# A change to a kernel

A Trainium2 kernel in raw Bass. Each change is traced through the code before it is run; then its result is given, and at the end why.

## The inputs

From the reference program:

~~~python
kernel_name = 'mk_adaln_ffn_d1_seqx_r2_1dd338'
~~~

The reference program's inputs, by name, type and shape:

~~~text
x: float32 [4, 1024, 512]
cond_512: float32 [4, 256]
L0_cond_W: float32 [1536, 512]
L0_cond_b: float32 [512]
L0_ffn_w1: float32 [2048, 512]
L0_ffn_b1: float32 [2048]
L0_ffn_w2: float32 [512, 2048]
L0_ffn_b2: float32 [512]
~~~

## The kernel

This version passes the check below. Parts that the changes do not touch are left out, as marked.

~~~python
from contextlib import ExitStack
import concourse.bass as bass
from concourse import mybir
ALU = mybir.AluOpType
ACT = mybir.ActivationFunctionType
AX = mybir.AxisListType
F32 = mybir.dt.float32
F32R = mybir.dt.float32r
BF16 = mybir.dt.bfloat16
I32 = mybir.dt.int32
I16 = mybir.dt.int16
I8 = mybir.dt.int8
U8 = mybir.dt.uint8
P = 128
TB = 512
EPS = 1e-8
LOWEST = -3.0e38
INT_EDGE = 2.0 ** 31
BANKS = 8
CONDB_AT, B1_AT = 64, 128
def adaln_quantized_ffn(nc, x, cond, cond_w, cond_b, w1, b1, w2, b2, out):
    B, S, D = x.shape
    C = cond.shape[1]
    F = w1.shape[0]
    T = B * S
    NB = T // TB
    KD = D // P
    FT = F // P
    TJ = TB // P
    KC = 2 * KD
    CK = C // P
    Q = P // 4
    SLOTS = NB // 2
    FQ = FT // 4
    WC = 4 * D
    HB = FT * TB
    assert S == 2 * TB and D == TB and F == WC and NB == 2 * B == 2 * KD and NB % 4 == 0
    x_blocks = x.rearrange("b s d -> (b s) d").rearrange("(n p j) d -> n p (j d)", p=P, j=TJ)
    out_blocks = out.rearrange("b s d -> (b s) d").rearrange("(n p j) d -> n p (j d)", p=P, j=TJ)
    cw_rows = cond_w.rearrange("(k p) o -> p k o", p=P)
    w1_chunks = w1.rearrange("(c j p) d -> c p j d", p=P, j=4)
    w2_chunks = w2.rearrange("(c p) f -> c p f", p=P)
    spill = nc.dram_tensor("hidden_spill", [SLOTS, P, HB], F32, kind="Internal").ap()
    with ExitStack() as ctx:
        def sb(name, shape, dt=F32, stack=ctx):
            return stack.enter_context(nc.sbuf_tensor(name, shape, dt))
        def sem(name):
            return ctx.enter_context(nc.semaphore(name))
        ident = sb("ident", [P, P])
        ident_bf = sb("ident_bf", [P, P], BF16)
        ones_row = sb("ones_row", [1, P])
        fold = sb("fold", [P, B])
        condb_col = sb("condb_col", [P, KD])
        b1_col = sb("b1_col", [P, FT])
# ... lines 55 to 63 left out
        wmax = sb("wmax", [P, 2, 4])
# ... lines 65 to 82 left out
        pool_r = sb("pool_r", [P, NB * 1024])
        pool_q = sb("pool_q", [P, 2 * WC])
        with ExitStack() as first:
            x_in = sb("x_in", [P, 2, TJ, D], F32, first)
            x_hi = sb("x_hi", [P, 2, KD, TB], F32R, first)
            x_lo = sb("x_lo", [P, 2, KD, TB], F32R, first)
            cw_hi = sb("cw_hi", [P, KD, D], F32R, first)
            cw_lo = sb("cw_lo", [P, KD, D], F32R, first)
        hidden = sb("hidden", [P, SLOTS * HB])
        raw = hidden[:, 2 * HB:4 * HB]
        cw_in = pool_r[:, 0:KD * D].rearrange("p (k o) -> p k o", k=KD)
        cw_rest = pool_r[:, KD * D:3 * KD * D].rearrange("p (k o) -> p k o", k=KC)
        w_steps = pool_r[:, 3 * KD * D:3 * KD * D + WC // 4].bitcast(I8)
        w_bf = pool_r[:, 3 * KD * D + WC // 4:3 * KD * D + WC // 4 + WC // 2].bitcast(BF16)
        rows = pool_r[:, 15 * WC // 4:4 * WC]
        cond_rows = rows[0:B, 0:C].rearrange("b (k p) -> b k p", k=CK)
        condb_rows = rows[0:KD, C:C + P]
        b1_rows = rows[0:FT, C + P:C + 2 * P]
        bias_in = rows[:, 0:(KD + CK) * Q].rearrange("p (k q) -> p k q", q=Q)
        act_q = pool_r[:, :].bitcast(BF16)
        x_res = pool_r
        w_in = pool_q[:, :].rearrange("p (b c) -> p b c", b=2)
# ... lines 105 to 109 left out
        bank = [ctx.enter_context(nc.psum_tensor(f"bank{i}", [P, 512], F32)) for i in range(BANKS)]
        XT = bank[0:4]
        REL = bank[4:6]
        WT = [bank[6][:, :].bitcast(BF16), bank[7][:, :].bitcast(BF16)]
        x0_landed = sem("x0_landed")
        x_landed = [sem("x_landed0"), sem("x_landed1")]
        cw_landed = [sem(f"cw_landed{k}") for k in range(KD)]
        rest_landed = sem("rest_landed")
        rows_landed = sem("rows_landed")
        b2_landed = sem("b2_landed")
        w_landed = [sem("w_landed0"), sem("w_landed1")]
        zeroed = sem("zeroed")
        ident_ready = sem("ident_ready")
        dve_step = sem("dve_step")
        cols_turned = sem("cols_turned")
        cw_hi_ready = sem("cw_hi_ready")
        cw_lo_ready = sem("cw_lo_ready")
        x_turned = sem("x_turned")
        hi_ready = sem("hi_ready")
        lo_ready = sem("lo_ready")
        rel_done = sem("rel_done")
        rel_taken = sem("rel_taken")
# ... lines 132 to 136 left out
        w_taken = sem("w_taken")
# ... lines 138 to 154 left out
        xres_landed = [sem("xres_landed0"), sem("xres_landed1")]
# ... lines 156 to 162 left out
        stored = [sem("stored0"), sem("stored1")]
# ... lines 164 to 166 left out
        @block.sync
        def _(sp):
            def load_x(n, par):
                sp.dma_start(x_in[:, par, :, :].rearrange("p j d -> p (j d)"),
                             x_blocks[bass.ds(n, 1), :, :].rearrange("a p c -> (a p) c")
                             ).then_inc(x_landed[par], 16)
            def load_w(chunks, n, par):
                dst = w_in[:, par, :]
                src = chunks[bass.ds(n, 1)]
                if chunks is w1_chunks:
                    dst = dst.rearrange("p (j d) -> p j d", j=4)
                    src = src.rearrange("a p j d -> (a p) j d")
                else:
                    src = src.rearrange("a p f -> (a p) f")
                sp.dma_start(dst, src).then_inc(w_landed[par], 16)
            def load_half(h, landed):
                half = slice(h * TJ // 2, (h + 1) * TJ // 2)
                sp.dma_start(x_in[:, 0, half, :].rearrange("p j d -> p (j d)"),
                             x_blocks[0, :, half.start * D:half.stop * D]).then_inc(landed, 16)
            def load_cw(chunks):
                for k in chunks:
                    sp.dma_start(cw_in[:, k, :], cw_rows[:, k, :]).then_inc(cw_landed[k], 16)
            load_half(0, x0_landed)
            load_cw(range(KD // 2))
            load_half(1, x_landed[0])
            sp.dma_start(cond_rows, cond.rearrange("b (k p) -> b k p", p=P)).then_inc(rows_landed, 16)
            sp.dma_start(condb_rows, cond_b.rearrange("(k p) -> k p", p=P)).then_inc(rows_landed, 16)
            sp.dma_start(b1_rows, b1.rearrange("(k p) -> k p", p=P)).then_inc(rows_landed, 16)
            load_cw(range(KD // 2, KD))
            load_x(1, 1)
            load_w(w1_chunks, 0, 0)
            load_w(w1_chunks, 1, 1)
# ... lines 199 to 201 left out
            for n in range(2):
                sp.wait_ge(x_turned, KD * (n + 1))
                load_x(n + 2, n)
                sp.wait_ge(w_steps_ready, 4 * (n + 1))
                load_w(w1_chunks, n + 2, n)
            sp.dma_start(cw_rest, cw_rows[:, KD:3 * KD, :]).then_inc(rest_landed, 16)
            sp.dma_start(b2_b[:, :], b2.partition_broadcast(P)).then_inc(b2_landed, 16)
            with sp.Fori(1, 3) as it:
                for par in range(2):
# ... lines 211 to 215 left out
            with sp.Fori(0, SLOTS // 2) as it:
                for par in range(2):
                    n = 2 * it + par
                    sp.wait_ge(spilled[par], 16 + 16 * FQ * it)
                    for q in range(FQ):
                        sp.wait_ge(h_taken, BANKS + FT * n + 4 * (q + 1))
                        sp.dma_start(
                            spill[bass.ds(n, 1), :, q * 4 * TB:(q + 1) * 4 * TB].rearrange("a p c -> (a p) c"),
                            hidden[:, bass.ds(n * HB + q * 4 * TB, 4 * TB)]).then_inc(spilled[par], 16)
            for i in range(SLOTS):
                sp.wait_ge(h_done, FT * (2 * i + 2))
                sp.wait_ge(xres_landed[i % 2], 16 * (i // 2))
                sp.dma_start(x_res[:, i * WC:(i + 1) * WC], x_blocks[i + SLOTS]).then_inc(xres_landed[i % 2], 16)
            for par in range(2):
                sp.wait_ge(spilled[par], 16 + 16 * FQ * SLOTS // 2)
            def reload(n, it, par):
                sp.wait_ge(reloaded[par], 16 + 16 * FQ * it)
                for q in range(FQ):
                    sp.wait_ge(hid_ready, 2 + FQ * n + q + 1)
                    sp.dma_start(
                        hidden[:, bass.ds(n * HB + q * 4 * TB, 4 * TB)],
                        spill[bass.ds(n, 1), :, q * 4 * TB:(q + 1) * 4 * TB].rearrange("a p c -> (a p) c")
                    ).then_inc(reloaded[par], 16)
            def store(n, slot, blk, par):
                sp.wait_ge(y_taken, 2 + n + 1)
                sp.dma_start(out_blocks[bass.ds(blk, 1), :, :].rearrange("a p c -> (a p) c"),
                             x_res[:, bass.ds(slot * WC, WC)]).then_inc(stored[par], 16)
            with sp.Fori(0, SLOTS // 2) as it:
                for par in range(2):
                    reload(2 * it + par, it, par)
                for par in range(2):
                    n = 2 * it + par
                    store(n, n, n + SLOTS, par)
                    sp.wait_ge(stored[par], 16 * (it + 1))
                    sp.wait_ge(xres_landed[par], 16 * (SLOTS // 2 + it))
                    sp.dma_start(x_res[:, bass.ds(n * WC, WC)],
                                 x_blocks[bass.ds(n, 1), :, :].rearrange("a p c -> (a p) c")
                                 ).then_inc(xres_landed[par], 16)
            for n in range(SLOTS - 1):
                store(n + SLOTS, n, n, n % 2)
            n = SLOTS - 1
            for i, (j, _, cols) in enumerate(last_pieces):
                sp.wait_ge(y_taken, 2 + NB - 1 + i + 1)
                sp.dma_start(out_blocks[n, :, j * D + cols.start:j * D + cols.stop],
                             x_res[:, n * WC + j * D + cols.start:n * WC + j * D + cols.stop]
                             ).then_inc(stored[1], 16)
            sp.wait_ge(stored[0], 16 * SLOTS)
            sp.wait_ge(stored[1], 16 * (SLOTS - 1 + len(last_pieces)))
        @block.gpsimd
        def _(pool):
            pool.memset(ident[:, :], 0.0).then_inc(zeroed, 1)
            pool.memset(ident_bf[:, :], 0.0).then_inc(zeroed, 1)
            pool.wait_ge(zeroed, 2)
            for m in (ident, ident_bf):
                pool.affine_select(out=m[:, :], in_=m[:, :], compare_op=ALU.not_equal, fill=1.0, base=0,
                                   pattern=[[-1, P]], channel_multiplier=1).then_inc(ident_ready, 1)
        @block.tensor
        def _(pe):
            pe.sem_inc(w_turned, 1)
            pe.wait_ge(ident_ready, 2)
            def keep_warm(products, moving, free_bank):
                for _ in range(products):
                    pe.matmul(free_bank[:, 0:moving.shape[-1]], ident_bf[:, :], moving, start=True, stop=True)
            def turn_x(n, it, par):
                pe.wait_ge(x_landed[par], 16 * (it + 1))
                for k in range(KD):
                    pe.wait_ge(lo_ready, KD * (n - 1) + k + 1)
                    for j in range(TJ):
                        mm = pe.transpose(XT[k][:, j * P:(j + 1) * P], x_in[:, par, j, k * P:(k + 1) * P],
                                          ident[:, :])
                    mm.then_inc(x_turned, 1)
            def relation(n, par, ot):
                pe.wait_ge(rel_taken, KD * n + ot + 1)
                for k in range(KD):
                    if ot == 0:
                        pe.wait_ge(lo_ready, KD * n + k + 1)
                        pe.wait_ge(cw_lo_ready, k + 1)
                    for m, (w, v) in enumerate(((cw_hi, x_hi), (cw_hi, x_lo), (cw_lo, x_hi))):
                        mm = pe.matmul(REL[ot % 2][:, :], w[:, k, ot * P:(ot + 1) * P], v[:, par, k, :],
                                       start=(k == 0 and m == 0), stop=(k == KD - 1 and m == 2))
                mm.then_inc(rel_done, 1)
            def turn_w(n, half):
                if half == 0:
                    pe.wait_ge(w_bf_ready, 1 + n + 1)
                pe.wait_ge(w_taken, 1 + 2 * n + half)
                for t in range(8):
                    c = (8 * half + t) * P
                    mm = pe.transpose(WT[half][:, t * P:(t + 1) * P], w_bf[:, c:c + P], ident_bf[:, :])
                mm.then_inc(w_turned, 1)
            for h, landed in enumerate((x0_landed, x_landed[0])):
                keep_warm((20, 9)[h], ident_bf[:, :], REL[0])
                pe.wait_ge(landed, 16)
                for k in range(KD):
                    for j in range(h * TJ // 2, (h + 1) * TJ // 2):
                        mm = pe.transpose(XT[k][:, j * P:(j + 1) * P], x_in[:, 0, j, k * P:(k + 1) * P],
                                          ident[:, :])
                    if h == 1:
                        mm.then_inc(x_turned, 1)
            pe.wait_ge(rows_landed, 48)
            turned = bank[7]
            for k in range(CK):
                pe.transpose(turned[:, k * B:(k + 1) * B], cond_rows[:, k, :], ident[0:B, 0:B])
            pe.transpose(turned[:, CONDB_AT:CONDB_AT + KD], condb_rows, ident[0:KD, 0:KD])
            pe.transpose(turned[:, B1_AT:B1_AT + FT], b1_rows, ident[0:FT, 0:FT]).then_inc(cols_turned, 1)
            with pe.Fori(0, NB // 2 - 1) as it:
                for par in range(2):
                    n = 2 * it + par
                    relation(n, par, 0)
                    turn_x(n + 1, it + par, 1 - par)
                    for ot in range(1, KD):
                        relation(n, par, ot)
                    for half in range(2):
                        turn_w(n, half)
            n = NB - 2
            relation(n, 0, 0)
            turn_x(n + 1, NB // 2 - 1, 1)
            for ot in range(1, KD):
                relation(n, 0, ot)
            for half in range(2):
                turn_w(n, half)
            pe.wait_ge(mean_ready, 2)
            pe.wait_ge(lo_ready, KD * (NB - 1) + 1)
            pe.wait_ge(rest_landed, 16)
            for k in range(KC):
                v = bias_in[:, k if k < KD else KD + (k - KD) % CK, :]
                mm = pe.matmul(XT[0][(k % 4) * Q:(k % 4 + 1) * Q, :], v, cw_rest[:, k, :],
# ... lines 342 to 354 left out
            def spread_peak(count, moving, free_bank):
                pe.wait_ge(top_ready, count)
                pe.transpose(XT[0][0:1, 0:P], col[:, :], ident[:, :]).then_inc(top_turned, 1)
                keep_warm(2, moving, free_bank)
                pe.wait_ge(peak_ready, count)
                pe.matmul(XT[1][:, 0:1], ones_row[:, :], peak[:, :], start=True, stop=True
                          ).then_inc(peak_spread, 1)
            for half in range(2):
                turn_w(n, half)
            pe.wait_ge(rel_taken, 2 + NB * KD - 1)
            keep_warm(1, w1_t[:, 0, 0:TB], bank[4])
            spread_peak(1, w1_t[:, 0, 0:TB], bank[4])
            pe.wait_ge(sw_ready, NB)
# ... lines 368 to 374 left out
            def product1(n, ft):
                pe.wait_ge(h_taken, FT * n + ft + 1)
                for k in range(KD):
                    mm = pe.matmul(bank[ft % BANKS][:, :], w1_t[:, k, ft * P:(ft + 1) * P],
                                   act_q[:, bass.ds(n * (KD * TB) + k * TB, TB)],
                                   start=(k == 0), stop=(k == KD - 1))
                mm.then_inc(h_done, 1)
# ... lines 382 to 401 left out
            def product2(n, par, tiles, first=False):
                for ft in range(FT):
                    if first and ft < 4:
                        pe.wait_ge(first_hid_ready, ft + 1)
                    elif ft % 4 == 0:
                        pe.wait_ge(hid_ready, 2 + FQ * n + ft // 4 + 1)
                    for j in tiles:
                        mm = pe.matmul(bank[TJ * par + j][:, :], hid_q[par][:, ft, j * P:(j + 1) * P],
                                       w2_t[:, ft, :], start=(ft == 0), stop=(ft == FT - 1))
                mm.then_inc(y_done, 1)
# ... lines 412 to 431 left out
        def _(act):
            def take_hi(n, par, chunks=range(KD)):
                for k in chunks:
                    act.wait_ge(x_turned, KD * n + k + 1)
                    act.activation(x_hi[:, par, k, :], XT[k][:, :], ACT.Copy,
                                   accum_out=xsum[:, bass.ds(n * KD + k, 1)]).then_inc(hi_ready, 1)
            def quantize_w(n, par, w2_rows):
                act.wait_ge(winv_ready, n + 1)
                act.wait_ge(w_bf_ready, 1 + n)
                for j in range(4):
                    s = 0 if w2_rows else j
                    act.activation(w_steps[:, j * D:(j + 1) * D], w_in[:, par, j * D:(j + 1) * D], ACT.Copy,
                                   scale=winv[:, par, s:s + 1]).then_inc(w_steps_ready, 1)
            def take_w1(n, half):
                act.wait_ge(w_turned, 1 + 2 * n + half + 1)
                for j in range(2):
                    ft = 4 * n + 2 * half + j
                    ins = act.activation(
                        w1_t[:, :, bass.ds(ft * P, P)],
                        WT[half][:, j * KD * P:(j + 1) * KD * P].rearrange("p (k f) -> p k f", k=KD), ACT.Copy)
                ins.then_inc(w_taken, 1)
            def take_w2(n, half):
                act.wait_ge(w_turned, 1 + 2 * n + half + 1)
                act.activation(w2_t[:, 8 * half:8 * half + 8, bass.ds((n - KD) * P, P)],
                               WT[half][:, :].rearrange("p (f d) -> p f d", f=8), ACT.Copy
                               ).then_inc(w_taken, 1)
            act.sem_inc(act_q_ready, 2)
            act.sem_inc(act_steps_ready, SLOTS + 1)
            def take_cw(k):
                act.wait_ge(cw_landed[k], 16)
                act.activation(cw_hi[:, k, :], cw_in[:, k, :], ACT.Copy).then_inc(cw_hi_ready, 1)
            for k in range(KD // 2):
                take_cw(k)
            take_hi(0, 0, range(KD // 2))
            for k in range(KD // 2, KD):
                take_cw(k)
                take_hi(0, 0, [k])
            with act.Fori(0, KD // 2) as it:
# ... lines 470 to 485 left out
            def quantize_act(n, b):
                act.wait_ge(act_q_ready, 1 + n)
                for k in range(KD):
                    ins = act.activation(act_steps[:, k * TB:(k + 1) * TB],
                                         raw[:, bass.ds((n * KD + k) * TB, TB)], ACT.Identity,
                                         scale=s_in_inv[:, 0:1], bias=bias1_inv[:, k, bass.ds(b, 1)])
                ins.then_inc(act_steps_ready, 1)
                act.wait_ge(act_steps_ready, SLOTS + 1 + n + 1)
                act.activation(act_q[:, bass.ds(n * (KD * TB), KD * TB)], act_steps, ACT.Copy
                               ).then_inc(act_q_ready, 1)
# ... lines 496 to 499 left out
            def quantize_hidden(n, slot, q):
                act.wait_ge(hid_ready, FQ * n + q + 1)
                for f in range(4):
                    ft = 4 * q + f
                    ins = act.activation(steps[:, q % 2, f, :], hidden[:, bass.ds(slot * HB + ft * TB, TB)],
                                         ACT.Copy, scale=s_quant[:, ft:ft + 1])
                ins.then_inc(steps_ready, 1)
# ... lines 507 to 522 left out
        def _(dve):
            done = [0]
            def step(ins):
                done[0] += 1
                ins.then_inc(dve_step, 1)
                dve.wait_ge(dve_step, done[0])
            def mark(ins):
                done[0] += 1
                ins.then_inc(dve_step, 1)
                return done[0]
            def take_lo(n, par, chunks=range(KD)):
                for k in chunks:
                    dve.wait_ge(hi_ready, KD * n + k + 1)
                    dve.tensor_tensor(x_lo[:, par, k, :], XT[k][:, :], x_hi[:, par, k, :].bitcast(F32),
                                      ALU.subtract).then_inc(lo_ready, 1)
            def take_relation(n, ot):
                dve.wait_ge(rel_done, KD * n + ot + 1)
                dve.tensor_scalar(raw[:, bass.ds((n * KD + ot) * TB, TB)], REL[ot % 2][:, :], 1.0, None,
                                  ALU.mult, ALU.max, accum_out=raw_max[:, bass.ds(n * KD + ot, 1)]
                                  ).then_inc(rel_taken, 1)
            def scale_w(n, it, par, w2_rows):
                base = done[0] + 2 * n
                cols = 1 if w2_rows else 4
                dve.wait_ge(w_landed[par], 16 * (it + 1))
                dve.tensor_reduce(wmax[:, par, 0:cols], w_in[:, par, :].rearrange("p (j d) -> p j d", j=cols),
                                  AX.X, ALU.max, apply_absolute_value=True).then_inc(dve_step, 1)
                dve.wait_ge(dve_step, base + 1)
                dve.tensor_scalar(wmax[:, par, 0:cols], wmax[:, par, 0:cols], EPS, 1.0 / 127.0, ALU.max, ALU.mult
                                  ).then_inc(dve_step, 1)
                dve.wait_ge(dve_step, base + 2)
                dve.tensor_copy(sw2[:, bass.ds(n - KD, 1)] if w2_rows else sw1[:, bass.ds(4 * n, 4)],
                                wmax[:, par, 0:cols]).then_inc(sw_ready, 1)
                dve.reciprocal(winv[:, par, 0:cols], wmax[:, par, 0:cols]).then_inc(winv_ready, 1)
            def cast_w(n):
                dve.wait_ge(w_steps_ready, 4 * (n + 1))
                dve.wait_ge(w_turned, 1 + 2 * n)
                dve.tensor_copy(w_bf, w_steps).then_inc(w_bf_ready, 1)
            step(dve.memset(ones_row[:, :], 1.0))
            step(dve.memset(hmax[:, :], LOWEST))
            step(dve.memset(raw_max[:, :], LOWEST))
            dve.sem_inc(rel_taken, 2)
            dve.sem_inc(w_bf_ready, 1)
            def take_cw_lo(k):
                dve.wait_ge(cw_landed[k], 16)
                dve.wait_ge(cw_hi_ready, k + 1)
                dve.tensor_tensor(cw_lo[:, k, :], cw_in[:, k, :], cw_hi[:, k, :].bitcast(F32), ALU.subtract
                                  ).then_inc(cw_lo_ready, 1)
            for k in range(KD // 2):
                take_cw_lo(k)
            take_lo(0, 0, range(KD // 2))
            for k in range(KD // 2, KD):
                take_cw_lo(k)
                take_lo(0, 0, [k])
            dve.wait_ge(ident_ready, 1)
            step(dve.tensor_reduce(fold[:, :], ident[:, :].rearrange("p (g q) -> p q g", q=Q)[:, 0:B, :],
                                   AX.X, ALU.add))
            dve.wait_ge(cols_turned, 1)
            step(dve.memset(rows[:, 0:(KD + CK) * Q], 0.0))
            step(dve.tensor_copy(bias_in[:, KD:KD + CK, 0:B],
                                 bank[7][:, 0:CK * B].rearrange("p (k b) -> p k b", k=CK)))
            step(dve.tensor_copy(condb_col[:, :], bank[7][:, CONDB_AT:CONDB_AT + KD]))
            dve.tensor_copy(b1_col[:, :], bank[7][:, B1_AT:B1_AT + FT]).then_inc(w_taken, 2)
            def phase1_block(n, it, par, w2_rows, last, means=False):
                if last:
                    scale_w(n, it, par, w2_rows)
                    dve.wait_ge(bias_done, 1)
                    dve.tensor_copy(bias_parts, XT[0][:, :]).then_inc(parts_ready, 1)
                    take_relation(n, 0)
                else:
                    take_relation(n, 0)
                    scale_w(n, it, par, w2_rows)
                    take_lo(n + 1, 1 - par, range(KD - 1))
                take_relation(n, 1)
                if not last:
                    take_lo(n + 1, 1 - par, [KD - 1])
                if last:
                    cast_w(n)
                    done[0] += 2 * NB
                    dve.wait_ge(bias_done, 2)
                    for k in range(KD):
                        ins = dve.tensor_scalar(bias1[:, k, :], XT[3][:, k * B:(k + 1) * B],
                                                condb_col[:, k:k + 1], None, ALU.add)
                    step(ins)
                take_relation(n, 2)
                if not last:
                    cast_w(n)
                if last:
                    dve.wait_ge(rel_taken, 2 + NB * KD - 1)
                    step(dve.tensor_tensor(top1[:, :, :], by_batch[:, 0], by_batch[:, 1], ALU.max))
                    step(dve.tensor_tensor(top1[:, :, :], top1[:, :, :],
                                           bias1[:, :, :].rearrange("p k b -> p b k"), ALU.add))
                    step(dve.tensor_reduce(col[:, :], top1[:, :, :], AX.XY, ALU.max))
                elif means:
                    halves = xsum[:, :].rearrange("p (b h k) -> p h k b", h=2, k=KD)
                    dve.wait_ge(hi_ready, NB * KD)
                    dve.tensor_tensor(bias_in[:, 0:KD, 0:B], halves[:, 0], halves[:, 1], ALU.add
                                      ).then_inc(mean_ready, 1)
                    dve.wait_ge(mean_ready, 1)
                    dve.tensor_scalar(bias_in[:, 0:KD, 0:B], bias_in[:, 0:KD, 0:B], 1.0 / S, None, ALU.mult
                                      ).then_inc(mean_ready, 1)
                take_relation(n, 3)
            by_batch = raw_max[:, :].rearrange("p (b h k) -> p h b k", h=2, k=KD)
            with dve.Fori(0, KD // 2) as it:
                for par in range(2):
                    phase1_block(2 * it + par, it, par, False, False)
            for n in range(KD, NB - 1):
                phase1_block(n, n // 2, n % 2, True, False, means=(n == NB - 2))
            phase1_block(NB - 1, NB // 2 - 1, 1, True, True)
            def scale_of(count, scale, inverse):
                dve.wait_ge(top_turned, count)
                row = XT[0][0:1, 0:P]
                dve.tensor_scalar(row, row, 1.0 / 255.0, EPS / 255.0, ALU.mult, ALU.max, accum_out=peak[:, :]
                                  ).then_inc(peak_ready, 1)
                dve.wait_ge(peak_spread, count)
                inverted = mark(dve.reciprocal(inverse[:, :], XT[1][:, 0:1]))
                copied = mark(dve.tensor_copy(scale[:, :], XT[1][:, 0:1]))
                return inverted, copied
            n = NB - 1
            dve.wait_ge(rel_taken, 2 + NB * KD)
            dve.tensor_scalar(col[:, :], raw_max[:, NB * KD - 1:NB * KD], bias1[:, KD - 1, B - 1:B], col[:, 0:1],
                              ALU.add, ALU.max).then_inc(top_ready, 1)
            _, copied = scale_of(1, s_in, s_in_inv)
            dve.wait_ge(dve_step, copied)
# ... lines 646 to 655 left out
            def rounded(value, as_int, kept):
                step(dve.tensor_copy(as_int, value))
                step(dve.tensor_scalar(kept, value, -INT_EDGE, INT_EDGE, ALU.max, ALU.min))
                step(dve.tensor_tensor(value, value, kept, ALU.subtract))
                step(dve.tensor_tensor(value, value, as_int, ALU.add))
# ... lines 661 to 664 left out
            def take_h(n, slot, spill_wait):
                if spill_wait is None:
                    dve.wait_ge(act_steps_ready, 1 + SLOTS * slot)
                else:
                    dve.wait_ge(*spill_wait)
                dve.wait_ge(h_taken, BANKS + FT * n)
                for ft in range(FT):
                    dve.wait_ge(h_done, FT * n + ft + 1)
                    dve.tensor_scalar(hidden[:, bass.ds(slot * HB + ft * TB, TB)], bank[ft % BANKS][:, :],
                                      qb1[:, ft:ft + 1], hmax[:, ft:ft + 1], ALU.add, ALU.max,
                                      accum_out=hmax[:, ft:ft + 1]).then_inc(h_taken, 1)
# ... lines 676 to 694 left out
            def cast_hidden(n, q, par):
                dve.wait_ge(steps_ready, FQ * n + q + 1)
                if q == 0:
                    dve.wait_ge(y_done, n)
                dve.tensor_scalar(hid_q[par][:, 4 * q:4 * q + 4, :], steps[:, q % 2, :, :], 0.0, 255.0,
                                  ALU.max, ALU.min).then_inc(hid_ready, 1)
            last_x = (SLOTS - 1) * WC
            def finish_last():
                for i, (j, y_bank, cols) in enumerate(last_pieces):
                    y, xs = y_bank[:, cols], x_res[:, last_x + j * D + cols.start:last_x + j * D + cols.stop]
                    dve.wait_ge(y_done, NB - 1 + 2 + i)
                    step(dve.tensor_tensor(y, y, s2_b[:, cols], ALU.mult))
                    dve.tensor_tensor(xs, xs, y, ALU.add).then_inc(y_taken, 1)
# ... lines 708 to 760 left out
_INS = ['x', 'cond_512', 'L0_cond_W', 'L0_cond_b', 'L0_ffn_w1', 'L0_ffn_b1', 'L0_ffn_w2', 'L0_ffn_b2']
def kernel(**inputs):
# ... lines 763 to 768 left out
    for name in _INS:
        a = _np.ascontiguousarray(inputs[name])
        arrays[f"in_{name}_dram"] = a
        args.append(nc.dram_tensor(f"in_{name}_dram", a.shape, _mybir.dt.from_np(a.dtype), kind="ExternalInput").ap())
    shape = inputs['x'].shape
    args.append(nc.dram_tensor("out_dram", shape, _mybir.dt.float32, kind="ExternalOutput").ap())
# ... lines 775 to 778 left out
~~~

## The check

Each version is built for the chip and then run in the instruction-level simulator with its race detector on. The run must end, and the outputs must be finite and agree with the reference within bounds. A version can fail by a data race, a semaphore race, a deadlock, NaN or inf, wrong values, a read of memory that it has not written, or a refusal by the build. The simulator fills memory that was never written with NaN and refuses most reads of bytes that still belong to an earlier tile. The race detector takes semaphore waits and drains, with what follows from them, as order. Queue order serves between TensorE's matmuls and transposes, except in the row-tile case below; on another engine it does not order a compute instruction's write after an earlier compute instruction's read, whatever the distance. It also counts as data races, when nothing orders them, two engines on one PSUM bank and 32-partition quadrant, reads included; two matmuls from different row tiles of one tiling mode into one bank and quadrant; and two Pool instructions in which different Q7 cores both read or both write the same 16 partitions, the cores being counted from each operand's start partition. A wait on an engine's compute instruction covers its earlier compute instructions. Most reads of SBUF or PSUM bytes last written under another tensor's name are refused, padding included.

## Change 1, to the kernel above

~~~diff
--- before.py
+++ after.py
@@ -35,8 +35,14 @@
     WC = 4 * D
     HB = FT * TB
     assert S == 2 * TB and D == TB and F == WC and NB == 2 * B == 2 * KD and NB % 4 == 0
-    x_blocks = x.rearrange("b s d -> (b s) d").rearrange("(n p j) d -> n p (j d)", p=P, j=TJ)
-    out_blocks = out.rearrange("b s d -> (b s) d").rearrange("(n p j) d -> n p (j d)", p=P, j=TJ)
+    R = 32
+    CG = P // R
+    TQ = TB // R
+    assert CG == KD and KD * R == P
+    x_blocks = x.rearrange("b s d -> (b s) d").rearrange("(n j p) d -> n p j d", p=P, j=TJ)
+    x_squares = x.rearrange("b s d -> (b s) d").rearrange("(n q i) (c e) -> n c i q e", q=TQ, i=R, c=CG)
+    out_blocks = out.rearrange("b s d -> (b s) d").rearrange("(n j p) d -> n p j d", p=P, j=TJ)
+    cw_turned = cond_w.rearrange("(g c k r) o -> g c r k o", c=CG, k=KD, r=R)
     cw_rows = cond_w.rearrange("(k p) o -> p k o", p=P)
     w1_chunks = w1.rearrange("(c j p) d -> c p j d", p=P, j=4)
     w2_chunks = w2.rearrange("(c p) f -> c p f", p=P)
@@ -83,7 +89,7 @@
         pool_r = sb("pool_r", [P, NB * 1024])
         pool_q = sb("pool_q", [P, 2 * WC])
         with ExitStack() as first:
-            x_in = sb("x_in", [P, 2, TJ, D], F32, first)
+            x_in = sb("x_in", [P, 2, TJ * D], F32, first)
             x_hi = sb("x_hi", [P, 2, KD, TB], F32R, first)
             x_lo = sb("x_lo", [P, 2, KD, TB], F32R, first)
             cw_hi = sb("cw_hi", [P, KD, D], F32R, first)
@@ -111,9 +117,8 @@
         XT = bank[0:4]
         REL = bank[4:6]
         WT = [bank[6][:, :].bitcast(BF16), bank[7][:, :].bitcast(BF16)]
-        x0_landed = sem("x0_landed")
         x_landed = [sem("x_landed0"), sem("x_landed1")]
-        cw_landed = [sem(f"cw_landed{k}") for k in range(KD)]
+        cw_landed = [sem("cw_landed0"), sem("cw_landed1")]
         rest_landed = sem("rest_landed")
         rows_landed = sem("rows_landed")
         b2_landed = sem("b2_landed")
@@ -167,9 +172,10 @@
         @block.sync
         def _(sp):
             def load_x(n, par):
-                sp.dma_start(x_in[:, par, :, :].rearrange("p j d -> p (j d)"),
-                             x_blocks[bass.ds(n, 1), :, :].rearrange("a p c -> (a p) c")
-                             ).then_inc(x_landed[par], 16)
+                for c in range(CG):
+                    sp.dma_start(x_in[c * R:(c + 1) * R, par, :].rearrange("i (q e) -> i q e", q=TQ),
+                                 x_squares[bass.ds(n, 1), c, :, :, :].rearrange("a i q e -> (a i) q e")
+                                 ).then_inc(x_landed[par], 16)
             def load_w(chunks, n, par):
                 dst = w_in[:, par, :]
                 src = chunks[bass.ds(n, 1)]
@@ -179,20 +185,10 @@
                 else:
                     src = src.rearrange("a p f -> (a p) f")
                 sp.dma_start(dst, src).then_inc(w_landed[par], 16)
-            def load_half(h, landed):
-                half = slice(h * TJ // 2, (h + 1) * TJ // 2)
-                sp.dma_start(x_in[:, 0, half, :].rearrange("p j d -> p (j d)"),
-                             x_blocks[0, :, half.start * D:half.stop * D]).then_inc(landed, 16)
-            def load_cw(chunks):
-                for k in chunks:
-                    sp.dma_start(cw_in[:, k, :], cw_rows[:, k, :]).then_inc(cw_landed[k], 16)
-            load_half(0, x0_landed)
-            load_cw(range(KD // 2))
-            load_half(1, x_landed[0])
+            load_x(0, 0)
             sp.dma_start(cond_rows, cond.rearrange("b (k p) -> b k p", p=P)).then_inc(rows_landed, 16)
             sp.dma_start(condb_rows, cond_b.rearrange("(k p) -> k p", p=P)).then_inc(rows_landed, 16)
             sp.dma_start(b1_rows, b1.rearrange("(k p) -> k p", p=P)).then_inc(rows_landed, 16)
-            load_cw(range(KD // 2, KD))
             load_x(1, 1)
             load_w(w1_chunks, 0, 0)
             load_w(w1_chunks, 1, 1)
@@ -204,7 +200,9 @@
                 load_x(n + 2, n)
                 sp.wait_ge(w_steps_ready, 4 * (n + 1))
                 load_w(w1_chunks, n + 2, n)
-            sp.dma_start(cw_rest, cw_rows[:, KD:3 * KD, :]).then_inc(rest_landed, 16)
+            for c in range(CG):
+                sp.dma_start(cw_rest[c * R:(c + 1) * R, 0:KD, :], cw_turned[1, c]).then_inc(rest_landed, 16)
+            sp.dma_start(cw_rest[:, KD:KC, :], cw_rows[:, 2 * KD:3 * KD, :]).then_inc(rest_landed, 16)
             sp.dma_start(b2_b[:, :], b2.partition_broadcast(P)).then_inc(b2_landed, 16)
             with sp.Fori(1, 3) as it:
                 for par in range(2):
@@ -225,7 +223,7 @@
             for i in range(SLOTS):
                 sp.wait_ge(h_done, FT * (2 * i + 2))
                 sp.wait_ge(xres_landed[i % 2], 16 * (i // 2))
-                sp.dma_start(x_res[:, i * WC:(i + 1) * WC], x_blocks[i + SLOTS]).then_inc(xres_landed[i % 2], 16)
+                sp.dma_start(x_res[:, i * WC:(i + 1) * WC].rearrange("p (j d) -> p j d", d=D), x_blocks[i + SLOTS]).then_inc(xres_landed[i % 2], 16)
             for par in range(2):
                 sp.wait_ge(spilled[par], 16 + 16 * FQ * SLOTS // 2)
             def reload(n, it, par):
@@ -238,8 +236,9 @@
                     ).then_inc(reloaded[par], 16)
             def store(n, slot, blk, par):
                 sp.wait_ge(y_taken, 2 + n + 1)
-                sp.dma_start(out_blocks[bass.ds(blk, 1), :, :].rearrange("a p c -> (a p) c"),
-                             x_res[:, bass.ds(slot * WC, WC)]).then_inc(stored[par], 16)
+                sp.dma_start(out_blocks[bass.ds(blk, 1), :, :, :].rearrange("a p j d -> (a p) j d"),
+                             x_res[:, bass.ds(slot * WC, WC)].rearrange("p (j d) -> p j d", d=D)
+                             ).then_inc(stored[par], 16)
             with sp.Fori(0, SLOTS // 2) as it:
                 for par in range(2):
                     reload(2 * it + par, it, par)
@@ -248,15 +247,15 @@
                     store(n, n, n + SLOTS, par)
                     sp.wait_ge(stored[par], 16 * (it + 1))
                     sp.wait_ge(xres_landed[par], 16 * (SLOTS // 2 + it))
-                    sp.dma_start(x_res[:, bass.ds(n * WC, WC)],
-                                 x_blocks[bass.ds(n, 1), :, :].rearrange("a p c -> (a p) c")
+                    sp.dma_start(x_res[:, bass.ds(n * WC, WC)].rearrange("p (j d) -> p j d", d=D),
+                                 x_blocks[bass.ds(n, 1), :, :, :].rearrange("a p j d -> (a p) j d")
                                  ).then_inc(xres_landed[par], 16)
             for n in range(SLOTS - 1):
                 store(n + SLOTS, n, n, n % 2)
             n = SLOTS - 1
             for i, (j, _, cols) in enumerate(last_pieces):
                 sp.wait_ge(y_taken, 2 + NB - 1 + i + 1)
-                sp.dma_start(out_blocks[n, :, j * D + cols.start:j * D + cols.stop],
+                sp.dma_start(out_blocks[n, :, j, cols],
                              x_res[:, n * WC + j * D + cols.start:n * WC + j * D + cols.stop]
                              ).then_inc(stored[1], 16)
             sp.wait_ge(stored[0], 16 * SLOTS)
@@ -276,16 +275,8 @@
             def keep_warm(products, moving, free_bank):
                 for _ in range(products):
                     pe.matmul(free_bank[:, 0:moving.shape[-1]], ident_bf[:, :], moving, start=True, stop=True)
-            def turn_x(n, it, par):
-                pe.wait_ge(x_landed[par], 16 * (it + 1))
-                for k in range(KD):
-                    pe.wait_ge(lo_ready, KD * (n - 1) + k + 1)
-                    for j in range(TJ):
-                        mm = pe.transpose(XT[k][:, j * P:(j + 1) * P], x_in[:, par, j, k * P:(k + 1) * P],
-                                          ident[:, :])
-                    mm.then_inc(x_turned, 1)
-            def relation(n, par, ot):
-                pe.wait_ge(rel_taken, KD * n + ot + 1)
+            def relation(n, par, ot, taken=None):
+                pe.wait_ge(rel_taken, KD * n + ot - 1 if taken is None else taken)
                 for k in range(KD):
                     if ot == 0:
                         pe.wait_ge(lo_ready, KD * n + k + 1)
@@ -302,40 +293,50 @@
                     c = (8 * half + t) * P
                     mm = pe.transpose(WT[half][:, t * P:(t + 1) * P], w_bf[:, c:c + P], ident_bf[:, :])
                 mm.then_inc(w_turned, 1)
-            for h, landed in enumerate((x0_landed, x_landed[0])):
-                keep_warm((20, 9)[h], ident_bf[:, :], REL[0])
-                pe.wait_ge(landed, 16)
+            def relation_by_depth():
                 for k in range(KD):
-                    for j in range(h * TJ // 2, (h + 1) * TJ // 2):
-                        mm = pe.transpose(XT[k][:, j * P:(j + 1) * P], x_in[:, 0, j, k * P:(k + 1) * P],
-                                          ident[:, :])
-                    if h == 1:
-                        mm.then_inc(x_turned, 1)
-            pe.wait_ge(rows_landed, 48)
-            turned = bank[7]
-            for k in range(CK):
-                pe.transpose(turned[:, k * B:(k + 1) * B], cond_rows[:, k, :], ident[0:B, 0:B])
-            pe.transpose(turned[:, CONDB_AT:CONDB_AT + KD], condb_rows, ident[0:KD, 0:KD])
-            pe.transpose(turned[:, B1_AT:B1_AT + FT], b1_rows, ident[0:FT, 0:FT]).then_inc(cols_turned, 1)
-            with pe.Fori(0, NB // 2 - 1) as it:
+                    pe.wait_ge(lo_ready, k + 1)
+                    pe.wait_ge(cw_lo_ready, k + 1)
+                    for ot in range(KD):
+                        for m, (w, v) in enumerate(((cw_hi, x_hi), (cw_hi, x_lo), (cw_lo, x_hi))):
+                            mm = pe.matmul(bank[4 + ot][:, :], w[:, k, ot * P:(ot + 1) * P], v[:, 0, k, :],
+                                           start=(k == 0 and m == 0), stop=(k == KD - 1 and m == 2))
+                        if k == KD - 1:
+                            mm.then_inc(rel_done, 1)
+            def turn_columns():
+                turned = bank[7]
+                pe.wait_ge(rows_landed, 48)
+                pe.wait_ge(rel_taken, KD)
+                for k in range(CK):
+                    pe.transpose(turned[:, k * B:(k + 1) * B], cond_rows[:, k, :], ident[0:B, 0:B])
+                pe.transpose(turned[:, CONDB_AT:CONDB_AT + KD], condb_rows, ident[0:KD, 0:KD])
+                pe.transpose(turned[:, B1_AT:B1_AT + FT], b1_rows, ident[0:FT, 0:FT]).then_inc(cols_turned, 1)
+            keep_warm(50, ident_bf[:, :], REL[0])
+            relation_by_depth()
+            for ot in range(2):
+                relation(1, 1, ot, taken=ot + 1)
+            turn_columns()
+            for half in range(2):
+                turn_w(0, half)
+            for ot in range(2, KD):
+                relation(1, 1, ot)
+            for half in range(2):
+                turn_w(1, half)
+            with pe.Fori(1, NB // 2 - 1) as it:
                 for par in range(2):
                     n = 2 * it + par
-                    relation(n, par, 0)
-                    turn_x(n + 1, it + par, 1 - par)
-                    for ot in range(1, KD):
+                    for ot in range(KD):
                         relation(n, par, ot)
                     for half in range(2):
                         turn_w(n, half)
             n = NB - 2
-            relation(n, 0, 0)
-            turn_x(n + 1, NB // 2 - 1, 1)
-            for ot in range(1, KD):
+            for ot in range(KD):
                 relation(n, 0, ot)
             for half in range(2):
                 turn_w(n, half)
             pe.wait_ge(mean_ready, 2)
             pe.wait_ge(lo_ready, KD * (NB - 1) + 1)
-            pe.wait_ge(rest_landed, 16)
+            pe.wait_ge(rest_landed, 16 * (CG + 1))
             for k in range(KC):
                 v = bias_in[:, k if k < KD else KD + (k - KD) % CK, :]
                 mm = pe.matmul(XT[0][(k % 4) * Q:(k % 4 + 1) * Q, :], v, cw_rest[:, k, :],
@@ -361,7 +362,7 @@
                           ).then_inc(peak_spread, 1)
             for half in range(2):
                 turn_w(n, half)
-            pe.wait_ge(rel_taken, 2 + NB * KD - 1)
+            pe.wait_ge(rel_taken, NB * KD - 1)
             keep_warm(1, w1_t[:, 0, 0:TB], bank[4])
             spread_peak(1, w1_t[:, 0, 0:TB], bank[4])
             pe.wait_ge(sw_ready, NB)
@@ -457,13 +458,15 @@
                                ).then_inc(w_taken, 1)
             act.sem_inc(act_q_ready, 2)
             act.sem_inc(act_steps_ready, SLOTS + 1)
+            for h in range(2):
+                ks = slice(h * KD // 2, (h + 1) * KD // 2)
+                for c in range(CG):
+                    act.dma_start(cw_in[c * R:(c + 1) * R, ks, :], cw_turned[0, c, :, ks, :]
+                                  ).then_inc(cw_landed[h], 16)
             def take_cw(k):
-                act.wait_ge(cw_landed[k], 16)
+                act.wait_ge(cw_landed[k // 2], 16 * CG)
                 act.activation(cw_hi[:, k, :], cw_in[:, k, :], ACT.Copy).then_inc(cw_hi_ready, 1)
-            for k in range(KD // 2):
-                take_cw(k)
-            take_hi(0, 0, range(KD // 2))
-            for k in range(KD // 2, KD):
+            for k in range(KD):
                 take_cw(k)
                 take_hi(0, 0, [k])
             with act.Fori(0, KD // 2) as it:
@@ -535,21 +538,27 @@
                     dve.wait_ge(hi_ready, KD * n + k + 1)
                     dve.tensor_tensor(x_lo[:, par, k, :], XT[k][:, :], x_hi[:, par, k, :].bitcast(F32),
                                       ALU.subtract).then_inc(lo_ready, 1)
+            def turn_x(n, it, par, chunks=range(KD)):
+                dve.wait_ge(x_landed[par], 16 * CG * (it + 1))
+                squares = x_in[:, par, :].rearrange("p (q k r) -> p k q r", q=TQ, k=KD)
+                for k in chunks:
+                    if n > 0:
+                        dve.wait_ge(lo_ready, KD * (n - 1) + k + 1)
+                    dve.transpose(XT[k][:, :].rearrange("p (q i) -> p q i", i=R), squares[:, k, :, :]
+                                  ).then_inc(x_turned, 1)
             def take_relation(n, ot):
                 dve.wait_ge(rel_done, KD * n + ot + 1)
-                dve.tensor_scalar(raw[:, bass.ds((n * KD + ot) * TB, TB)], REL[ot % 2][:, :], 1.0, None,
+                y_bank = bank[4 + ot] if n == 0 else REL[ot % 2]
+                dve.tensor_scalar(raw[:, bass.ds((n * KD + ot) * TB, TB)], y_bank[:, :], 1.0, None,
                                   ALU.mult, ALU.max, accum_out=raw_max[:, bass.ds(n * KD + ot, 1)]
                                   ).then_inc(rel_taken, 1)
             def scale_w(n, it, par, w2_rows):
-                base = done[0] + 2 * n
                 cols = 1 if w2_rows else 4
                 dve.wait_ge(w_landed[par], 16 * (it + 1))
-                dve.tensor_reduce(wmax[:, par, 0:cols], w_in[:, par, :].rearrange("p (j d) -> p j d", j=cols),
-                                  AX.X, ALU.max, apply_absolute_value=True).then_inc(dve_step, 1)
-                dve.wait_ge(dve_step, base + 1)
-                dve.tensor_scalar(wmax[:, par, 0:cols], wmax[:, par, 0:cols], EPS, 1.0 / 127.0, ALU.max, ALU.mult
-                                  ).then_inc(dve_step, 1)
-                dve.wait_ge(dve_step, base + 2)
+                step(dve.tensor_reduce(wmax[:, par, 0:cols], w_in[:, par, :].rearrange("p (j d) -> p j d", j=cols),
+                                       AX.X, ALU.max, apply_absolute_value=True))
+                step(dve.tensor_scalar(wmax[:, par, 0:cols], wmax[:, par, 0:cols], EPS, 1.0 / 127.0,
+                                       ALU.max, ALU.mult))
                 dve.tensor_copy(sw2[:, bass.ds(n - KD, 1)] if w2_rows else sw1[:, bass.ds(4 * n, 4)],
                                 wmax[:, par, 0:cols]).then_inc(sw_ready, 1)
                 dve.reciprocal(winv[:, par, 0:cols], wmax[:, par, 0:cols]).then_inc(winv_ready, 1)
@@ -560,36 +569,44 @@
             step(dve.memset(ones_row[:, :], 1.0))
             step(dve.memset(hmax[:, :], LOWEST))
             step(dve.memset(raw_max[:, :], LOWEST))
-            dve.sem_inc(rel_taken, 2)
             dve.sem_inc(w_bf_ready, 1)
             def take_cw_lo(k):
-                dve.wait_ge(cw_landed[k], 16)
+                dve.wait_ge(cw_landed[k // 2], 16 * CG)
                 dve.wait_ge(cw_hi_ready, k + 1)
                 dve.tensor_tensor(cw_lo[:, k, :], cw_in[:, k, :], cw_hi[:, k, :].bitcast(F32), ALU.subtract
                                   ).then_inc(cw_lo_ready, 1)
-            for k in range(KD // 2):
-                take_cw_lo(k)
-            take_lo(0, 0, range(KD // 2))
-            for k in range(KD // 2, KD):
+            turn_x(0, 0, 0, [0, 1])
+            for k in range(KD):
                 take_cw_lo(k)
                 take_lo(0, 0, [k])
-            dve.wait_ge(ident_ready, 1)
-            step(dve.tensor_reduce(fold[:, :], ident[:, :].rearrange("p (g q) -> p q g", q=Q)[:, 0:B, :],
-                                   AX.X, ALU.add))
-            dve.wait_ge(cols_turned, 1)
-            step(dve.memset(rows[:, 0:(KD + CK) * Q], 0.0))
-            step(dve.tensor_copy(bias_in[:, KD:KD + CK, 0:B],
-                                 bank[7][:, 0:CK * B].rearrange("p (k b) -> p k b", k=CK)))
-            step(dve.tensor_copy(condb_col[:, :], bank[7][:, CONDB_AT:CONDB_AT + KD]))
-            dve.tensor_copy(b1_col[:, :], bank[7][:, B1_AT:B1_AT + FT]).then_inc(w_taken, 2)
-            def phase1_block(n, it, par, w2_rows, last, means=False):
+                if k + 2 < KD:
+                    turn_x(0, 0, 0, [k + 2])
+            def take_columns():
+                dve.wait_ge(ident_ready, 1)
+                step(dve.tensor_reduce(fold[:, :], ident[:, :].rearrange("p (g q) -> p q g", q=Q)[:, 0:B, :],
+                                       AX.X, ALU.add))
+                dve.wait_ge(cols_turned, 1)
+                step(dve.memset(rows[:, 0:(KD + CK) * Q], 0.0))
+                step(dve.tensor_copy(bias_in[:, KD:KD + CK, 0:B],
+                                     bank[7][:, 0:CK * B].rearrange("p (k b) -> p k b", k=CK)))
+                step(dve.tensor_copy(condb_col[:, :], bank[7][:, CONDB_AT:CONDB_AT + KD]))
+                dve.tensor_copy(b1_col[:, :], bank[7][:, B1_AT:B1_AT + FT]).then_inc(w_taken, 2)
+            def phase1_block(n, it, par, w2_rows, last, means=False, first=False, columns=False):
                 if last:
                     scale_w(n, it, par, w2_rows)
                     dve.wait_ge(bias_done, 1)
                     dve.tensor_copy(bias_parts, XT[0][:, :]).then_inc(parts_ready, 1)
                     take_relation(n, 0)
+                elif first:
+                    turn_x(1, 0, 1)
+                    scale_w(n, it, par, w2_rows)
+                    take_lo(1, 1, range(KD - 1))
+                    take_relation(0, 0)
                 else:
+                    turn_x(n + 1, it + par, 1 - par)
                     take_relation(n, 0)
+                    if columns:
+                        take_columns()
                     scale_w(n, it, par, w2_rows)
                     take_lo(n + 1, 1 - par, range(KD - 1))
                 take_relation(n, 1)
@@ -597,7 +614,6 @@
                     take_lo(n + 1, 1 - par, [KD - 1])
                 if last:
                     cast_w(n)
-                    done[0] += 2 * NB
                     dve.wait_ge(bias_done, 2)
                     for k in range(KD):
                         ins = dve.tensor_scalar(bias1[:, k, :], XT[3][:, k * B:(k + 1) * B],
@@ -607,7 +623,7 @@
                 if not last:
                     cast_w(n)
                 if last:
-                    dve.wait_ge(rel_taken, 2 + NB * KD - 1)
+                    dve.wait_ge(rel_taken, NB * KD - 1)
                     step(dve.tensor_tensor(top1[:, :, :], by_batch[:, 0], by_batch[:, 1], ALU.max))
                     step(dve.tensor_tensor(top1[:, :, :], top1[:, :, :],
                                            bias1[:, :, :].rearrange("p k b -> p b k"), ALU.add))
@@ -622,9 +638,8 @@
                                       ).then_inc(mean_ready, 1)
                 take_relation(n, 3)
             by_batch = raw_max[:, :].rearrange("p (b h k) -> p h b k", h=2, k=KD)
-            with dve.Fori(0, KD // 2) as it:
-                for par in range(2):
-                    phase1_block(2 * it + par, it, par, False, False)
+            for n in range(KD):
+                phase1_block(n, n // 2, n % 2, False, False, first=(n == 0), columns=(n == 1))
             for n in range(KD, NB - 1):
                 phase1_block(n, n // 2, n % 2, True, False, means=(n == NB - 2))
             phase1_block(NB - 1, NB // 2 - 1, 1, True, True)
@@ -638,7 +653,7 @@
                 copied = mark(dve.tensor_copy(scale[:, :], XT[1][:, 0:1]))
                 return inverted, copied
             n = NB - 1
-            dve.wait_ge(rel_taken, 2 + NB * KD)
+            dve.wait_ge(rel_taken, NB * KD)
             dve.tensor_scalar(col[:, :], raw_max[:, NB * KD - 1:NB * KD], bias1[:, KD - 1, B - 1:B], col[:, 0:1],
                               ALU.add, ALU.max).then_inc(top_ready, 1)
             _, copied = scale_of(1, s_in, s_in_inv)
~~~

### Trace

1. The hunks in order.
 - Views: `x_blocks`/`out_blocks` become `(n j p)`; `x_squares`, `cw_turned` and R=32, CG=4, TQ=16 are added.
 - `x_in` is flattened, same size.
 - Semaphores: `x0_landed` goes; `cw_landed` shrinks to two.
 - sp: `load_x` is four DMAs; half loads and cw loads go; `cw_rest` is five DMAs; x_res loads and stores use 3-D views.
 - PE: `turn_x` goes; `relation` waits on `KD*n+ot-1`; `relation_by_depth` (banks 4..7) and `turn_columns` are added; block 1 is peeled.
 - ACT: issues eight cw DMAs, and k order is interleaved.
 - DVE: gets `turn_x` through `dve.transpose` into XT; `scale_w` uses `step`; `rel_taken` loses its +2; `take_columns` moves into block 1; the loop over n<KD is unrolled.

2. Sizes. The assert gives D=TB=512, so KD=TJ=4, NB=8, B=4, S=1024, WC=2048, FT=16, SLOTS=4. `rows` is 512 wide and holds C+2P columns, so C=256 and CK=2. `cw_rows[:, KD:3*KD]` needs 12 chunks, so three groups of 512 rows. CG=4 equals KD and KD*R=128, so the new assert holds.

3. Is the transposed layout right? `x_squares` puts token q*32+i, feature c*128+e at `x_in[c*32+i, par, q*128+e]`. `"p (q k r) -> p k q r"` splits e=k*32+r. The Trainium skill (VectorE) says a DVE transpose works on independent 32×32 blocks. Block (c,q) moves [i,r] to [r,i], so XT[k][c*32+r, q*32+i] is feature c*128+k*32+r of token q*32+i. `cw_turned[0, c, :, ks, :]` puts row c*128+k*32+r at `cw_in[c*32+r, k]`. The contraction rows agree in every k.

4. Does the mean still meet its weights? `xsum` holds features in the new order, and `cw_rest[c*R:(c+1)*R, 0:KD, :]` takes `cw_turned[1, c]` in that order. The cond part keeps rows 2*KD..3*KD with `cond_rows` unchanged. It agrees.

5. Token order. XT column t is now token t. A later P-wide slice j covers tokens j*128+p, and `x_blocks`/`out_blocks` `(n j p)` place the same token at [p, j]. The last pieces use `out_blocks[n, :, j, cols]`, the same place. Residual and output agree.

6. Shapes. `"a p j d -> (a p) j d"` merges a size-1 axis whose stride is 262144 against p stride 512; `load_w` already does exactly this on `w1_chunks`. The transpose operands are both [128,16,32] F32; a 4-byte write to PSUM by VectorE is allowed, and 512 F32 fill one bank. Whether the builder takes an fp32 transpose with a PSUM output is not stated by the Trainium skill, beyond listing the usual destination as SBUF. No printed rule refuses it; a small risk is kept.

7. Load counts. One `load_x` posts 4×16=64, and `turn_x` waits `16 * CG * (it + 1)`. Block 2 reuses x_landed[0], but `load_x(2, 0)` follows `x_turned` 4, whose transposes followed 64. So 128 can only be met by block 2. cw: four DMAs per half, wait 64 for k//2. rest: five DMAs, wait 80. Each wait is for the full sum.

8. First blocks on DVE. `turn_x(0,...,[0,1])` raises x_turned to 2. ACT runs `take_cw(0)`, `take_hi(0,0,[0])`; DVE runs `take_cw_lo(0)`, then `take_lo` on hi_ready 1, then transposes XT[2]. This repeats to k=3 with no cycle.

9. Does anything still hold ACT from overwriting `x_hi[par]` while PE reads it? The PE-side x_turned used to carry that order. Now `turn_x(n+1)` starts block n on DVE, after `take_relation(n-1, 3)`, which waits rel_done KD*n. ACT's `take_hi(n+1)` waits on those transposes. For n=1: x_hi[0] is rewritten after rel_done 4. For n=6 (x_hi[1]): after rel_done 24, which covers relation(5). Block 1 is the first use of half 1. The same wait orders `x_lo`. Closed.

10. XT reuse. `turn_x(n)` waits `lo_ready` KD*(n-1)+k+1; that subtract itself waited for hi_ready, so both readers are done before the transposing write. For the last block, the PE bias product into XT[0] waits `lo_ready` 29, and lo follows the transpose. `x_in` is reloaded only after x_turned, now raised by its DVE reader.

11. Banks 4..7. Block 0 accumulates one ot per bank, start only at k=0,m=0, and rel_done rises in ot order at k=3. `take_relation(0, ot)` reads bank 4+ot. `relation(1,1,0, taken=1)` and `(1,1,1, taken=2)` rewrite banks 4 and 5 after their reads. Bank 7 is reused after `rel_taken` KD=4. Bank 6 in `turn_w(0,0)` needs w_taken 1, which comes from the b1_col copy, after DVE's reads of bank 7.

12. Is there a cycle around `take_columns`? DVE block 0: turn_x(1), scale_w(0), take_lo(1,0..2), take 0,1, lo 3, take 2, cast_w(0), take 3. `cast_w(0)` needs `quantize_w(0)`, which needs winv_ready 1 and w_bf_ready 1, both given. PE then reaches relation(1,0) and (1,1), and turn_columns on rel_taken 4. DVE block 1: turn_x(2), take(1,0) on rel_done 5, `take_columns` on cols_turned, w_taken +2; PE runs turn_w(0), then relation(1,2) on rel_taken 5 and relation(1,3) on 6. cast_w(1) needs w_turned 3, already issued. DVE's take_lo(2) needs ACT's take_hi(2). ACT's loop body is left out, but the earlier code put take_lo(n+1) before cast_w(n) on DVE, so take_hi(n+1) must already precede take_w1(n). No cycle appears.

13. sp progress. turn_x(3) in block 2 needs x loaded after w_steps_ready 4 and x_turned 8, met in block 0. The lines of `Fori(1, 3)` are left out; blocks 4..7 need x_turned of blocks 2..5, each transposed earlier than needed.

14. Counters. Old waits KD*n+ot+1 with +2 equal new KD*n+ot-1. For n=7, ot=3 that is 30. The final waits 31 and 32 lose their 2 likewise. A hidden wait on rel_taken would still expect the +2, but none is printed. `scale_w` adds two steps through `step` in an unrolled loop, so `done[0] += 2 * NB` rightly goes: NB calls give the same total. PE covers n=0,1 peeled, 2..5 in the loop, 6 after it; turn_w runs each once, in order.

15. WAR inside `scale_w`: wmax[par] for n is rewritten after cast_w(n-2), which waits for quantize_w(n-2), which waits for winv_ready after the reads. Queue order is not relied upon. `rows` memset follows cols_turned, so PE's reads of `cond_rows` are over.

16. Weighing. No fault was found. The riskiest new access is ACT's rewriting of `x_hi[par]` with x_turned now raised by DVE, closed by `take_relation(n, 3)` ending each block before the next `turn_x`. What remains is the builder's view of the PSUM transpose and the unseen lines. The forecast is that the version passes.

Verdict before the run: it passes the check (chance of passing: 83 in 100).

### Result

The version passed the check. It also gave the right result on a Trainium2 chip.

## Why change 1 passed

A near version failed with a data race:

~~~text
RaceCondition: Single-core race (core 0)
WRITE(pool_r) without proper synchronization with prior op WRITE(pool_r) which is DVE instruction #39, but this WRITE is only synchronized with DVE instructions through #32.
Prior Instruction I-2957 : DVE Memset wait:S[cols_turned]>=1 out=[dt.float32@pool_r_set+7680:[[8192, 128], [1, 192]]] mode=Const constant=0  update:S[dve_step]++1
Current Instruction I-2959 : DVE TensorCopy wait:S[dve_step]>=5 out=[dt.float32@pool_r_set+7808:[[8192, 128], [32, 2], [1, 4]]] in=[dt.float32@bank7_set:[[512, 128], [1, 8]]]  update:S[dve_step]++1
~~~

From that version to this one:

~~~diff
--- before.py
+++ after.py
@@ -554,13 +554,10 @@
                                   ).then_inc(rel_taken, 1)
             def scale_w(n, it, par, w2_rows):
-                base = done[0] + 2 * n
                 cols = 1 if w2_rows else 4
                 dve.wait_ge(w_landed[par], 16 * (it + 1))
-                dve.tensor_reduce(wmax[:, par, 0:cols], w_in[:, par, :].rearrange("p (j d) -> p j d", j=cols),
-                                  AX.X, ALU.max, apply_absolute_value=True).then_inc(dve_step, 1)
-                dve.wait_ge(dve_step, base + 1)
-                dve.tensor_scalar(wmax[:, par, 0:cols], wmax[:, par, 0:cols], EPS, 1.0 / 127.0, ALU.max, ALU.mult
-                                  ).then_inc(dve_step, 1)
-                dve.wait_ge(dve_step, base + 2)
+                step(dve.tensor_reduce(wmax[:, par, 0:cols], w_in[:, par, :].rearrange("p (j d) -> p j d", j=cols),
+                                       AX.X, ALU.max, apply_absolute_value=True))
+                step(dve.tensor_scalar(wmax[:, par, 0:cols], wmax[:, par, 0:cols], EPS, 1.0 / 127.0,
+                                       ALU.max, ALU.mult))
                 dve.tensor_copy(sw2[:, bass.ds(n - KD, 1)] if w2_rows else sw1[:, bass.ds(4 * n, 4)],
                                 wmax[:, par, 0:cols]).then_inc(sw_ready, 1)
@@ -618,5 +615,4 @@
                 if last:
                     cast_w(n)
-                    done[0] += 2 * NB
                     dve.wait_ge(bias_done, 2)
                     for k in range(KD):
~~~

The weak place is the private count `done[0]` in the DVE block. A `step` waits for `dve_step` to reach `done[0]`, so the count must include every earlier increment.

In the near version `scale_w` raised `dve_step` twice without raising `done[0]`. It used `base = done[0] + 2 * n` and settled up only with `done[0] += 2 * NB`. Change 1 moves the columns into block 1, after `scale_w(0)`. Three start memsets and two `scale_w` increments make `dve_step` 5, while `done[0]` is 3. The fold `step` waits for 4, and the `step` around the memset of `rows` waits for 5. Both values are already there. The following `tensor_copy` to `bias_in` is thus not held behind the memset: the message prints `wait:S[dve_step]>=5` on the copy and names the Memset as the unordered prior write.

In the passing version `step(dve.tensor_reduce(...))` and `step(dve.tensor_scalar(...))` count both, so the memset waits for 7, a value it must itself produce. The 2*NB lump goes as well, since eight unrolled calls count 16 one by one.

Before change 1 the columns ran ahead of every `scale_w`, which kept the count exact. The rule, that queue order does not complete one DVE write before the next, comes from the message; the Trainium skill (VectorE) measures the related stale read-after-write.

The trace in hindsight. Step 14 decided the count: `scale_w` goes through `step` in an unrolled loop, and 8 calls of 2 equal the removed `2 * NB`. It did not say that the old counting would have let the moved `take_columns` through early, at 5 instead of 7. Step 9 closes the reuse of `x_hi`, and step 12 the cycle around the columns. Steps 12 and 13 rested partly on left-out ACT and sp loop lines; step 14 left hidden waits on `rel_taken` open, and step 6 left the builder's view of an fp32 transpose into PSUM open. The pass settles these for the build and the simulator, and the chip run gave the right result as well.

To carry over. When a block of DVE instructions that wait on a running semaphore count is moved past other increments of that semaphore, recount the value at each wait: one that is met without the instruction just issued does not hold the next one behind it.
